# A change to a kernel

A Trainium2 kernel in raw Bass. Each change is traced through the code before it is run; then its result is given, and at the end why.

## The inputs

From the reference program:

~~~python
kernel_name = 'mk_gnn_preln_d4_gnn_r8_78c9fd'
~~~

The reference program's inputs, by name, type and shape:

~~~text
x: float32 [6250, 64]
src: int32 [206250]
dst: int32 [206250]
edge_type_16: int32 [206250]
edge_type_32: int32 [206250]
edge_weight: float32 [206250]
L1_gnn_beta: float32 [2]
L2_gnn_weight: float32 [16, 64, 64]
L3_gnn_basis: float32 [30, 64, 64]
L3_gnn_coeff: float32 [32, 30]
L3_gnn_self_weight: float32 [64, 64]
L3_gnn_bias: float32 [64]
~~~

## The kernel

This version passes the check below. Parts that the changes do not touch are left out, as marked.

~~~python
import concourse.bass as bass
from concourse import mybir
from contextlib import ExitStack
F32 = mybir.dt.float32
BF16 = mybir.dt.bfloat16
I32 = mybir.dt.int32
ALU = mybir.AluOpType
ACT = mybir.ActivationFunctionType
AX = mybir.AxisListType.X
P = 128
ITEMS = 6
RING = 6
LONG = 12
PART = 3
CREDIT = 16
D = 64
ROW = D + 1
FIELDS = 6
# ... lines 19 to 24 stand in the diff
    def __init__(self, nodes, edges, rel_a, rel_b, bases):
        self.nodes, self.edges = nodes, edges
        self.rel_a, self.rel_b, self.bases = rel_a, rel_b, bases
        self.blocks = -(-nodes // P)
        self.last = nodes - (self.blocks - 1) * P
        self.lanes, self.cols = P, -(-edges // P)
        self.full, self.rest = edges // self.cols, edges % self.cols
        self.stage = max(c for c in range(1, 27) if self.cols % (2 * c) == 0)
        self.stages = self.cols // (2 * self.stage)
        ends = [min(3, self.stages), min(8, self.stages)]
        while ends[-1] < self.stages:
# ... lines 36 to 42 stand in the diff
        self.items = self.groups * ITEMS
        self.banks = -(-self.blocks // PER_BANK)
        assert self.blocks == self.banks * PER_BANK and self.banks < 8
# ... lines 46 to 48 left out
    def __init__(self, rnd, slot, ring=RING):
        self.turn, self.part = rnd, slot // RING
        self.rnd = rnd * (ring // RING) + self.part if ring > RING else rnd
        self.slot = slot % RING
        self.two, self.three = slot % 2, slot % 3
        self.g = rnd * ring + slot
def gnn_program(nc, x, src, dst, type_a, type_b, weight, beta, w_a, basis, coeff, w_self, bias, out):
    pl = Plan(x.shape[0], src.shape[0], w_a.shape[0], coeff.shape[0], basis.shape[0])
    NB, LANES, COLS, NI, NG = pl.blocks, pl.lanes, pl.cols, pl.items, pl.groups
    CH = pl.stage
# ... lines 59 to 61 left out
    bins_dst = scratch("bins_dst", (P * NI, FIELDS), I32)
# ... lines 63 to 66 left out
    CHUNK = RING * ITEMS * P
    FULL_TURNS = NI // P
    locals_ = scratch("locals_", ((FULL_TURNS + 1) * P * P,), BF16)
    ctx = ExitStack()
    with ctx:
        def sb(name, shape, dt=F32):
            return ctx.enter_context(nc.sbuf_tensor(name, shape, dt))
        def sem(name):
            return ctx.enter_context(nc.semaphore(name))
        WCOLS = (pl.rel_a + pl.rel_b + 1) * D
# ... lines 77 to 85 stand in the diff
        src_c, dst_c, typ_c = zcol(0, I32), zcol(1, I32), zcol(2, I32)
        wgt_c, pos_c, tmp_c, run_c = zcol(3), zcol(5), zcol(6), zcol(7)
        bin_c, hot_c = zcol(4, BF16)[:, 0:COLS], zcol(4, BF16)[:, COLS:2 * COLS]
        tmp_i, run_i = zcol(6, I32), zcol(7, I32)
        out_w, in_w, key_f, out_exp = zcol(5), zcol(7), zcol(4), zcol(3)
# ... lines 91 to 99 stand in the diff
        pdi = pd[:, 0:NI * FIELDS].rearrange("p (n f) -> p n f", f=FIELDS)
        pdf = pd[:, 0:NI * FIELDS].bitcast(F32).rearrange("p (n f) -> p n f", f=FIELDS)
        basis_sb = pd[0:pl.bases, 0:D * D].bitcast(F32)
# ... lines 103 to 116 left out
        msg = Z[:, o:o + 2 * ITEMS * ROW].rearrange("p (s j f) -> p s j f", s=2, j=ITEMS)
        o = 2 * NB * D
        hot_32 = Z[:, o:o + 2 * ITEMS * P].rearrange("p (s j e) -> p s j e", s=2, j=ITEMS)
        o += 2 * ITEMS * P
        hot_f = Z[:, o:o + 2 * ITEMS * P].rearrange("p (s j n) -> p s j n", s=2, j=ITEMS)
# ... lines 122 to 131 stand in the diff
        msg_d = pay_d[:, o:o + 3 * ITEMS * ROW].bitcast(F32).rearrange("p (s j f) -> p s j f", s=3, j=ITEMS)
        assert o <= NB * ROW and o + 3 * ITEMS * ROW <= NB * (ROW + D)
        stg = pay_d[:, NB * ROW:NB * ROW + 8 * 512].bitcast(F32).rearrange("p (s c) -> p s c", s=8)
        w_f32 = Z[:, 2 * NB * D:2 * NB * D + WCOLS]
        w_parts = weights[:, 0:3 * WCOLS // 2].bitcast(BF16).rearrange("p (k c) -> p k c", k=3)
        WIDE = 512
        CHUNKS = -(-NI // WIDE)
        iota = sb("iota", [P, WIDE])
# ... lines 140 to 143 left out
        before = sb("before", [P, P])
        ones = sb("ones", [P, P])
        ones_b = sb("ones_b", [P, P], BF16)
        zeros = sb("zeros", [P, P])
# ... lines 148 to 160 left out
        wide = sb("wide", [1, 1], I32)
        guard = sb("guard", [P, 1])
        node_no = sb("node_no", [P, 2])
# ... lines 164 to 172 stand in the diff
        local_t = hot_t.rearrange("p s j e -> p (s j e)")[:, 0:(FULL_TURNS + 1) * P].rearrange("p (c l) -> p c l", l=P)
        less_ident_b = sb("less_ident_b", [P, P], BF16)
        less_lane = sb("less_lane", [P, 1])
# ... lines 176 to 183 stand in the diff
        keep = sb("keep", [P, RING, ITEMS])
        reached = hot_t[0:NB, :, :, :].rearrange("p s j n -> p (s j n)")
        shifted = sb("shifted", [P, 2, ITEMS])
        run_max = sb("run_max", [P, NB])
        out_sum = sb("out_sum", [P, NB])
        col_a = sb("col_a", [P, NB])
        col_b = sb("col_b", [P, NB])
        col_c = sb("col_c", [P, NB])
        h_parts = sb("h_parts", [P, 2, 4 * D], BF16)
        h_rest = sb("h_rest", [P, 2, D])
# ... lines 194 to 206 stand in the diff
        loaded_dst, loaded_src, loaded_w, loaded_types = sem("loaded_dst"), sem("loaded_src"), sem("loaded_w"), sem("loaded_types")
        loaded_basis, loaded_small = sem("loaded_basis"), sem("loaded_small")
        iota_made, consts_made = sem("iota_made"), sem("consts_made")
        relw_made, relw_kept, relw_stored = sem("relw_made"), sem("relw_kept"), sem("relw_stored")
        pads_made, pads_stored = sem("pads_made"), sem("pads_stored")
# ... lines 212 to 215 left out
        staged = [sem("staged0"), sem("staged1")]
        scattered = [sem("scattered0"), sem("scattered1")]
        scatters_started = sem("scatters_started")
        bins_loaded_d = sem("bins_loaded_d")
# ... lines 220 to 226 stand in the diff
        dve_step = sem("dve_step")
        dve_asks_act, act_answers = sem("dve_asks_act"), sem("act_answers")
# ... lines 229 to 233 left out
        blk_turned, ht_kept = sem("blk_turned"), sem("ht_kept")
# ... lines 235 to 238 left out
        idx_ready = sem("idx_ready")
        gathers_started = sem("gathers_started")
        gathered = [sem(f"gathered{s}") for s in range(RING)]
        local_turned, local_kept, local_stored = sem("local_turned"), sem("local_kept"), sem("local_stored")
# ... lines 243 to 248 stand in the diff
        msg_made, summed, added, part_added = sem("msg_made"), sem("summed"), sem("added"), sem("part_added")
        def done(n):
            return n + 1 + CREDIT
        EDGE, AGNN, PLAIN = "edge", "agnn", "plain"
        class Pass:
            def __init__(self, kind, every, gather, own, column=0, table=None):
# ... lines 255 to 260 left out
                self.local = pdf[:, :, 1]
            def gathers(self, at):
                return self.nth * -(-(NG - at.slot) // RING) + at.rnd
# ... lines 264 to 273 stand in the diff
            return one.with_bounds(min_val=0, max_val=(pl.banks - 1) * 512 + (PER_BANK - 1) * ROW)
        def run_pass(eng, steps, table=None, wanted=0, count=NG, ring=RING):
            low, high = min(o for o, _ in steps), max(o for o, _ in steps)
            first = -low
            rounds = (count - high - first) // ring
            def read(start, n):
# ... lines 280 to 286 stand in the diff
                known = read(base, n) if table is not None and n > 0 else ()
                for i in turns:
                    for off, step in steps:
                        g = i + off
                        if 0 <= g < count:
                            at = At(g // ring, g % ring, ring)
                            if table is not None and off == wanted:
                                at.known = known[(g - base) * table[1]:(g - base + 1) * table[1]]
                            step(at)
            edge(range(-high, first))
            with eng.Fori(0, rounds) as t:
                for k in range(ring):
                    if table is not None and k % PART == 0:
                        known = read(t * ring + (first + k + wanted), PART)
                    for off, step in steps:
                        g = first + k + off
                        at = At(t + g // ring, g % ring, ring)
                        if table is not None and off == wanted:
                            at.known = known[k % PART * table[1]:(k % PART + 1) * table[1]]
                        step(at)
            rest = range(first + ring * rounds, count - low)
            for i in range(0, len(rest), PART):
                edge(rest[i:i + PART])
# ... lines 310 to 313 left out
        def bank(k, at, c):
# ... lines 315 to 319 left out
        def copy_piece(eng, copy, k, at, c):
            slot = at.slot * PER[k] + c
# ... lines 322 to 327 stand in the diff
        LOCAL_TURNS = -(-(FULL_TURNS + (NI % P > 0)) // 4)
        LOCAL_STORES = 16 * (1 + (NI % P > 0))
# ... lines 330 to 334 left out
        def _(sp):
# ... lines 336 to 360 left out
            for part, end in enumerate(pl.ends):
                sp.wait_ge(pay_ready, part + 1)
# ... lines 363 to 366 left out
                with sp.Fori(0, end - first) as t:
                    for s in range(2):
                        sp.wait_ge(scattered[s], (t + first) * (16 * CH))
# ... lines 370 to 375 stand in the diff
            if NI % P:
                sp.dma_start(locals_[FULL_TURNS * P * P:NI * P].rearrange("(n l) -> n l", l=P),
                             local_t[0:NI % P, FULL_TURNS, :]).then_inc(local_stored, 16)
            sp.wait_ge(local_stored, LOCAL_STORES)
            def chunk(own, c, s, size):
                sp.wait_ge(pen_made, done(own + (c - 1) * RING - 1))
                sp.dma_start(local_row[:, s, 0:size], locals_[bass.ds(c * CHUNK, size)].unsqueeze(0).to_broadcast([P, size])).then_inc(local_loaded[s], 16)
# ... lines 383 to 409 left out
        def _(pool):
# ... lines 411 to 418 left out
            g.memset(pdf[:, :, 1], -1.0)
            g.memset(pdf[:, :, 2:4], 0.0)
# ... lines 421 to 434 stand in the diff
                def fetch(at):
                    n = ps_.gather + at.g
                    u = at.g + (ps_.gather if ps_.scaled else ps_.every)
                    pool.wait_ge(idx_ready, done(n))
                    pool.wait_ge(used, done(u - RING))
                    pool.sem_inc(gathers_started, 1)
                    for j in range(ITEMS):
                        nc.gpsimd.indirect_dma_start(
                            rows[:, at.slot, j, 0:width], None, ps_.table,
                            bass.IndirectOffsetOnAxis(ap=idx[:, at.slot, j:j + 1], axis=0)).then_inc(gathered[at.slot], 16)
# ... lines 445 to 448 left out
            for k, ps_ in enumerate(p_plain):
                for slot in range(2 * PER[k]):
                    pool.wait_ge(chunk_stored[slot], 16 * (stores_before(k, slot) + blocks_of(slot // PER[k])) + 1)
# ... lines 452 to 458 stand in the diff
            nc.scalar.activation(paydf[:, :, 3], tmp_c, ACT.Exp, scale=0.5)
            nc.scalar.activation(out_exp, out_w, ACT.Exp).then_inc(exps_made, 1)
            for k in range(8):
                act.wait_ge(relw_made, k + 1)
                nc.scalar.copy(relw_sb[:, k * 512:(k + 1) * 512], pbig[0:pl.rel_b, k % 4, :]).then_inc(relw_kept, 1)
# ... lines 464 to 468 left out
            def work(ps_):
# ... lines 470 to 478 left out
                def narrow_hots(at):
                    act.wait_ge(pen_made, done(own + at.g))
                    act.wait_ge(edge_max, done(own + at.g - RING))
                    nc.scalar.activation(hot_t[:, at.slot, :, :].rearrange("p j e -> p (j e)"), pen_t[:, at.slot, :], ACT.Relu,
                                         bias=ones[:, 0:1], scale=-1.0 / BIG).then_inc(hot_t_made, 1)
                def wide_hots(at):
                    act.wait_ge(dst_rows, done(own + at.g - 2))
                    nc.scalar.activation(hot_32[:, at.two, :, :].rearrange("p j e -> p (j e)"), pen_t[:, at.slot, :], ACT.Relu,
                                         bias=ones[:, 0:1], scale=-1.0 / BIG).then_inc(hot_32_made, 1)
# ... lines 488 to 494 stand in the diff
                def factors(at):
                    act.wait_ge(fallen, done(own + at.g))
                    act.wait_ge(added, done(own + at.g - RING))
                    nc.scalar.activation(keep[:, at.slot, :], fall[:, at.two, :], ACT.Exp, scale=-1.0).then_inc(keep_made, 1)
                def scores_rounded(at):
                    act.wait_ge(spread, done(own + at.g - 2))
                    act.wait_ge(scored, done(own + at.g))
                    nc.scalar.copy(score_b[:, at.two, :], score[:, at.three, :]).then_inc(scored_b, 1)
                steps = []
# ... lines 504 to 558 left out
            work(p_plain[0])
            build(1)
# ... lines 561 to 567 stand in the diff
            def link(ins):
                steps[0] += 1
                ins.then_inc(dve_step, 1)
                dve.wait_ge(dve_step, steps[0])
# ... lines 572 to 613 left out
            is_wide = nc.values_load_multi_w_load_instructions(
                wide[0:1, 0:1], engines=[dve.engine], min_val=0, max_val=1,
                skip_runtime_bounds_check_because="the result of a comparison")[1][0]
# ... lines 617 to 701 left out
            for c in range(CHUNKS):
                link(v.tensor_scalar(first_col[:, c:c + 1], p_col[0:NB, 0:1], float(-c * WIDE), None, ALU.add))
                n = min(WIDE, NI - c * WIDE)
                last = v.tensor_scalar(reached[:, c * WIDE:c * WIDE + n], iota[0:NB, 0:n], first_col[:, c:c + 1], None, ALU.is_ge)
            last.then_inc(reached_made, 1)
# ... lines 707 to 723 stand in the diff
            link(v.tensor_scalar(tmp_i, src_c, 7, None, ALU.arith_shift_right))
# ... lines 725 to 743 stand in the diff
            def layer_norm():
                link(v.reduce_sum(col_a[:, :], x_sb[:, :, :], AX))
                link(v.tensor_scalar(col_a[:, :], col_a[:, :], 1.0 / D, None, ALU.mult))
# ... lines 747 to 757 left out
            def over(col, a):
                return col[:, BANKED[a]].unsqueeze(2).to_broadcast([P, PER_BANK, D])
            def norm_begun(a):
                x_a, h_a, col = x_sb[:, BANKED[a], :], h_sb[:, BANKED[a], :], col_a[:, BANKED[a]]
# ... lines 762 to 767 left out
            def norm_ended(a, answer):
                h_a, col = h_sb[:, BANKED[a], :], col_a[:, BANKED[a]]
# ... lines 770 to 772 left out
            def table_begun(a):
                h_a, col = h_sb[:, BANKED[a], :], col_b[:, BANKED[a]]
                link(v.tensor_tensor(sq_7, h_a, h_a, ALU.mult))
                return asking(v.reduce_sum(col, sq_7, AX))
            def table_ended(k, a, answer):
                h_a, col = h_sb[:, BANKED[a], :], col_b[:, BANKED[a]]
                dve.wait_ge(act_answers, answer)
                link(v.tensor_scalar(col, col, NORM_EPS, None, ALU.max))
# ... lines 781 to 809 stand in the diff
                    v.tensor_tensor(prod[:, at.two, :, :], rows[:, at.slot, :, 0:D], p_row[:, at.two, :, :],
                                    ALU.mult).then_inc(multiplied, 1)
                def dot_products(at):
                    dve.wait_ge(multiplied, done(ps_.own + at.g))
                    v.reduce_sum(dot[:, at.two, :], prod[:, at.two, :, :], AX).then_inc(dotted, 1)
                def scores(at):
                    dve.wait_ge(dotted, done(ps_.own + at.g))
                    v.tensor_tensor(score[:, at.three, :], dot[:, at.two, :], rows[:, at.slot, :, D], ALU.mult).then_inc(scored, 1)
# ... lines 818 to 824 stand in the diff
                def new_maxima(at):
                    o = at.slot * ITEMS
                    dve.wait_ge(group_max, done(own + at.g))
                    v.tensor_tensor_scan(run[:, o:o + ITEMS], items(fresh, at), gmax[:, at.two, :], run_at(at, -1),
                                         ALU.add, ALU.max).then_inc(max_made, 1)
                def rises(at):
                    o = at.slot * ITEMS
                    dve.wait_ge(max_made, done(own + at.g))
                    if at.slot == 0:
                        v.tensor_tensor(rise[:, at.three, 0:1], run_at(at, -1), run_at(at, 0), ALU.subtract)
                        v.tensor_tensor(rise[:, at.three, 1:ITEMS], run[:, o:o + ITEMS - 1], run[:, o + 1:o + ITEMS],
                                        ALU.subtract).then_inc(risen, 1)
                    else:
                        v.tensor_tensor(rise[:, at.three, :], run[:, o - 1:o + ITEMS - 1], run[:, o:o + ITEMS],
                                        ALU.subtract).then_inc(risen, 1)
                def less_maxima(at):
                    dve.wait_ge(edge_max, done(own + at.g))
                    v.tensor_tensor(shifted[:, at.two, :], score[:, at.three, :], p_max[:, 0:ITEMS], ALU.subtract).then_inc(shift_made, 1)
# ... lines 843 to 853 stand in the diff
                def sum_of(j):
                    def one_sum(at):
                        if j == 0:
                            dve.wait_ge(summed, done(e + at.g))
                            dve.wait_ge(keep_made, done(own + at.g))
# ... lines 859 to 865 stand in the diff
                    return one_sum
                if ps_.kind == PLAIN:
                    run_pass(dve, [(1, one_hots)])
                elif ps_.kind == EDGE:
                    run_pass(dve, [(1, one_hots), (0, messages)])
                else:
# ... lines 872 to 878 stand in the diff
                    dve.wait_ge(sums_closed, own // NG + 1)
            def build(k):
                def split(at):
                    n, two = k * NB + at.g, at.slot
# ... lines 883 to 931 left out
            v.tensor_tensor(tab_0, h_sb[:, :, :], bc(col_a[:, :]), ALU.mult).then_inc(table_made, 1)
            dve.wait_ge(bins_loaded_d, 16)
            for b in range(LOCAL_TURNS):
                dve.wait_ge(local_turned, b + 1)
                whole = min(4, FULL_TURNS - 4 * b)
                last = v.tensor_copy(local_t[:, 4 * b:4 * b + whole, :], p_sum[:, 0:whole * P].rearrange("p (c l) -> p c l", l=P)) if whole else None
# ... lines 938 to 943 stand in the diff
            for a in range(pl.banks + 3):
                if a < pl.banks:
                    edge_root[a] = asking(v.tensor_scalar(col_c[:, BANKED[a]], sums_7[:, a, :, D], 1e-30, None, ALU.max))
# ... lines 947 to 971 left out
            v.memset(rows[:, :, :, D], 1.0).then_inc(ones_set, 1)
# ... lines 973 to 978 stand in the diff
            link(v.tensor_tensor(by_bank(sq), sums_7[:, :, :, 0:D], by_bank(bc(col_a[:, :])), ALU.mult))
            v.tensor_tensor(x_sb[:, :, :], x_sb[:, :, :], sq, ALU.add).then_inc(out_made, 1)
        @block.tensor
        def _(pe):
            for s in (dst_rows, spread, edge_max, summed, blk_turned, self_made, *chunk_made):
                pe.sem_inc(s, CREDIT)
            mm = nc.tensor.matmul
            pe.wait_ge(consts_made, 1)
            pe.wait_ge(extremes_made, 1)
            for k in range(2):
                last = mm(p_max[0:1, k * P:(k + 1) * P], extremes[:, k:k + 1], ident[:, :], start=True, stop=True)
# ... lines 990 to 992 left out
            is_wide = nc.values_load_multi_w_load_instructions(
                wide[0:1, 0:1], engines=[pe.engine], min_val=0, max_val=1,
                skip_runtime_bounds_check_because="the result of a comparison")[1][0]
# ... lines 996 to 1011 left out
            mm(p_cnt[:, 64:64 + NB], ones[0:LANES, :], lane_bin[0:LANES, :], start=True, stop=True).then_inc(offsets_made, 1)
            pe.wait_ge(first_made, 1)
            mm(p_col[0:NB, 0:1], bin_first[0:1, :], ones[0:1, 0:1], start=True, stop=True).then_inc(first_col_made, 1)
            pe.wait_ge(reached_made, 1)
            for c in range(CHUNKS):
# ... lines 1017 to 1049 stand in the diff
                def maxima_of_edges(at):
                    pe.wait_ge(hot_t_made, done(own + at.g))
                    pe.wait_ge(shift_made, done(own + at.g - 1))
                    pe.wait_ge(max_made, done(own + at.g))
                    for j in range(ITEMS):
                        k = at.slot * ITEMS + j
                        last = mm(p_max[:, j:j + 1], hot_t[:, at.slot, j, :], run[:, k:k + 1], start=True, stop=True)
                    last.then_inc(edge_max, 1)
                def sums_per_item(at):
# ... lines 1059 to 1064 stand in the diff
                    last.then_inc(summed, 1)
                def sums_per_node(at):
                    pe.wait_ge(hot_f_direct, done(own + at.g))
                    if ps_.scaled:
                        pe.wait_ge(msg_made, done(ps_.gather + at.g))
                    else:
                        pe.wait_ge(gathered[at.slot], (ps_.gathers(at) + 1) * (16 * ITEMS))
                    for j in range(ITEMS):
                        given = msg_d[:, at.three, j, :] if ps_.scaled else rows[:, at.slot, j, :]
                        last = mm(node_sums[:, bass.ds(place_at(at, j), ROW)], hot_d[:, at.three, j, :], given, start=False, stop=False)
# ... lines 1075 to 1081 stand in the diff
                    for a in range(pl.banks):
                        mm(ps[:, a, :], zeros_b[0:1, 0:P], zeros_b[0:1, :], start=True, stop=False)
                    run_pass(pe, [(0, sums_per_node)], places, 0)
                    for a in range(pl.banks):
                        last = mm(ps[:, a, :], zeros_b[0:1, 0:P], zeros_b[0:1, :], start=False, stop=True)
                    last.then_inc(sums_closed, 1)
            def build(k):
                first_col_of = (0, pl.rel_a * D)[k]
                def turn_blocks(at):
                    pe.wait_ge(blk_split, done(k * NB + at.g))
                    for q in range(2):
                        last = nc.tensor.transpose(p_turn[:, at.slot, q * P:(q + 1) * P], h_parts[:, at.slot, q * P:(q + 1) * P], ident_b[:, :])
                    last.then_inc(blk_turned, 1)
                def product(to, at, col, n):
                    for part, q in enumerate((0, 0, 1)):
                        last = mm(to, ht[:, at.slot, q * P:(q + 1) * P], w_parts[:, part, col:col + n],
# ... lines 1098 to 1112 left out
            for b in range(LOCAL_TURNS):
                if b:
                    pe.wait_ge(local_kept, b)
                for c in range(4 * b, min(4 * b + 4, FULL_TURNS + (NI % P > 0))):
                    n = min(P, NI - c * P)
                    last = nc.tensor.transpose(p_sum[0:n, c % 4 * P:(c % 4 + 1) * P], pdf[:, c * P:c * P + n, 1], ident[:, :])
# ... lines 1119 to 1147 left out
~~~

## The check

Each version is built for the chip and then run in the instruction-level simulator with its race detector on. The run must end, and the outputs must be finite and agree with the reference within bounds. A version can fail by a data race, a semaphore race, a deadlock, NaN or inf, wrong values, a read of memory that it has not written, or a refusal by the build. The simulator fills memory that was never written with NaN and refuses most reads of bytes that still belong to an earlier tile.

## Change 1, to the kernel above

~~~diff
--- before.py
+++ after.py
@@ -19,6 +19,7 @@
 PER_BANK = 7
 BIG = float(2 ** 100)
 LN_EPS = 1e-5
+TURNS = 4
 NORM_EPS = 1e-12
 RANGE = 40.0
 class Plan:
@@ -36,7 +37,7 @@
             ends.append(min(ends[-1] + 12, self.stages))
         self.ends = sorted(set(ends))
         assert self.ends[0] > 1
-        self.piece = max(c for c in range(1, 7) if self.cols % c == 0)
+        self.piece = max(c for c in range(1, 14) if self.cols % c == 0)
         slots = self.lanes * self.cols
         most = (slots + self.blocks * (P - 1)) // P
         self.groups = -(-most // ITEMS)
@@ -77,9 +78,10 @@
         ZW = max(8 * COLS, 2 * NB * D + NB * ROW + (RING + 2) * ITEMS * ROW,
                  2 * NB * D + WCOLS)
         Z = sb("Z", [P, ZW])
-        pay_d = sb("pay_d", [P, max(COLS * (FIELDS + 1), NB * ROW + max(NB * D + CHUNK, 8 * 512))], I32)
+        SPAN = (pl.banks - 1) * 512 + PER_BANK * ROW
+        pay_d = sb("pay_d", [P, max(COLS * (FIELDS + 1), 2 * SPAN + CHUNK, NB * ROW + 8 * 512)], I32)
         PC = pl.piece
-        weights = sb("weights", [P, max(3 * WCOLS // 2, COLS + 2 * PC * (P + NB))])
+        weights = sb("weights", [P, max(3 * WCOLS // 2, COLS)])
         pd = sb("pd", [P, max(NI * FIELDS, 2 * D * D)], I32)
         def zcol(k, dt=F32):
             return Z[0:LANES, k * COLS:(k + 1) * COLS].bitcast(dt) if dt != F32 else Z[0:LANES, k * COLS:(k + 1) * COLS]
@@ -91,9 +93,13 @@
         payd = pay_d[0:LANES, 0:COLS * (FIELDS + 1)].rearrange("p (c f) -> p c f", f=FIELDS + 1)
         paydf = pay_d[0:LANES, 0:COLS * (FIELDS + 1)].bitcast(F32).rearrange("p (c f) -> p c f", f=FIELDS + 1)
         typ_b = weights[0:LANES, 0:COLS].bitcast(I32)
-        o = COLS + 2 * PC * P
-        low_hot = weights[0:LANES, COLS:o].rearrange("p (s c n) -> p s c n", s=2, c=PC)
-        high_exp = weights[0:LANES, o:o + 2 * PC * NB].rearrange("p (s c n) -> p s c n", s=2, c=PC)
+        o = TURNS * (PC * P // 2)
+        low_hot = pd[:, 0:o].bitcast(BF16).rearrange("p (s c n) -> p s c n", s=TURNS, c=PC)
+        even = PC * 3 * NB + PC * 3 * NB % 2
+        parted = pd[:, o:o + TURNS * even // 2].bitcast(BF16).rearrange("p (s m) -> p s m", s=TURNS)
+        o += TURNS * even // 2
+        assert o + 2 * PC * NB <= NI * FIELDS
+        exp_3 = Z[:, COLS:COLS + 3 * COLS // 2].bitcast(BF16).rearrange("p (k c) -> p k c", k=3)
         low_c, high_c = hot_c, bin_c
         item_tmp = Z[:, 6 * COLS:6 * COLS + NI]
         slot_d = sb("slot_d", [P, 2, CH, FIELDS + 1], I32)
@@ -122,10 +128,9 @@
         assert 4 * ITEMS * P <= NB * ROW
         pen_t = Z[:, NB * D:NB * D + RING * ITEMS * P // 2].bitcast(BF16).rearrange("p (s c) -> p s c", s=RING)
         assert RING * ITEMS * P // 2 <= NB * D
-        acc = pay_d[:, 0:NB * ROW].bitcast(F32).rearrange("p (b f) -> p b f", f=ROW)
-        o = NB * ROW
-        unit = pay_d[:, o:o + NB * D].bitcast(F32).rearrange("p (b f) -> p b f", f=D)
-        o += NB * D
+        acc = pay_d[:, 0:SPAN].bitcast(F32)
+        unit = pay_d[:, SPAN:2 * SPAN].bitcast(F32)
+        o = 2 * SPAN
         local_row = pay_d[:, o:o + CHUNK].bitcast(BF16).rearrange("p (s c) -> p s c", s=2)
         o = 3 * ITEMS * P
         hot_d = pay_d[:, 0:o].bitcast(F32).rearrange("p (s j n) -> p s j n", s=3, j=ITEMS)
@@ -164,9 +169,9 @@
         cand = sb("cand", [P, P])
         node_max = sb("node_max", [P, P])
         block_max = sb("block_max", [P, 1])
-        block_of, place_of = Z[0:1, COLS:COLS + NI].bitcast(I32), Z[32:33, COLS:COLS + NI].bitcast(I32)
-        packs = sb("packs", [33, NI // 2], I32)
-        blocks, places = (packs[0:1, 0:NI // 3], ITEMS // 3), (packs[32:33, 0:NI // 2], ITEMS // 2)
+        place_of = Z[0:1, COLS:COLS + NI].bitcast(I32)
+        packs = sb("packs", [1, NI // 2], I32)
+        places = packs[0:1, 0:NI // 2], ITEMS // 2
         fresh = sb("fresh", [P, NI])
         idx = sb("idx", [P, RING, ITEMS], I32)
         hot_t = sb("hot_t", [P, RING, ITEMS, P], BF16)
@@ -176,8 +181,6 @@
         score = sb("score", [P, 3, ITEMS])
         score_b = sb("score_b", [P, 2, ITEMS], BF16)
         prod = sb("prod", [P, 2, ITEMS, D])
-        dot = sb("dot", [P, 2, ITEMS])
-        gmax = sb("gmax", [P, 2, ITEMS])
         run = sb("run", [P, RING * ITEMS], BF16)
         rise = sb("rise", [P, 3, ITEMS])
         fall = sb("fall", [P, 2, ITEMS])
@@ -194,13 +197,22 @@
         ht = sb("ht", [P, 2, 2 * P], BF16)
         ps = ctx.enter_context(nc.psum_tensor("ps", [P, 8, 512], F32))
         pbig, prow, p_max, p_sum = ps[:, 0:4, :], ps[:, 4:6, :], ps[:, 6, :], ps[:, 7, :]
-        p_v = pbig.rearrange("p (s a) c -> p s a c", s=2)
+        p_v = pbig[:, 0:2, :]
+        numbers_2, numbers_7 = ps[:, 2, 0:P], ps[:, 7, 0:P]
+        dot = ps[:, 2, P:P + 2 * ITEMS].rearrange("p (s j) -> p s j", s=2)
+        gmax = ps[:, 2, P + 2 * ITEMS:P + 4 * ITEMS].rearrange("p (s j) -> p s j", s=2)
+        p_factor = ps[:, 7, P:P + 3 * ITEMS].rearrange("p (s j) -> p s j", s=3)
+        p_exp = ps[:, 3, 0:2 * ITEMS].rearrange("p (s j) -> p s j", s=2)
         HALF = ITEMS // 2
         p_row = prow[:, :, 0:ITEMS * D].rearrange("p s (j f) -> p s j f", j=ITEMS)
         p_items = p_sum
+        high_hot = pbig.rearrange("p (s a) c -> p s (a c)", s=2)[:, :, 0:PC * NB].rearrange("p s (c b) -> p s c b", c=PC)
+        iota_ps = ps[:, 6, 0:P]
         node_sums = ps[:, 0:pl.banks, :].rearrange("p a c -> p (a c)")
         sums_7 = ps[:, 0:pl.banks, 0:PER_BANK * ROW].rearrange("p a (b f) -> p a b f", f=ROW)
         block_ps = pbig.rearrange("p a c -> p (a c)")
+        def banked(a, width, bank):
+            return a[:, bank * 512:bank * 512 + PER_BANK * ROW].rearrange("p (b f) -> p b f", f=ROW)[:, :, 0:width]
         def by_bank(a):
             return a.rearrange("p (a b) f -> p a b f", b=PER_BANK)
         p_cnt, p_col, p_turn = prow[:, 0, :], prow[:, 1, :], prow[:, :, 0:P].bitcast(BF16)
@@ -220,7 +232,8 @@
         x_cleared, x_loaded = sem("x_cleared"), sem("x_loaded")
         extremes_made, extremes_turned, wide_made, guard_spread = sem("extremes_made"), sem("extremes_turned"), sem("wide_made"), sem("guard_spread")
         less_guard, exps_made, tails_made = sem("less_guard"), sem("exps_made"), sem("tails_made")
-        high_made, piece_made, piece_used, out_summed = sem("high_made"), sem("piece_made"), sem("piece_used"), sem("out_summed")
+        exps_split, high_made, piece_made, piece_used, out_summed = sem("exps_split"), sem("high_made"), sem("piece_made"), sem("piece_used"), sem("out_summed")
+        iota_spread = sem("iota_spread")
         wide_set, masked, joined, numbered, reduced = sem("wide_set"), sem("masked"), sem("joined"), sem("numbered"), sem("reduced")
         cand_made, cand_turned, block_max_made, node_max_spread, node_max_kept = sem("cand_made"), sem("cand_turned"), sem("block_max_made"), sem("node_max_spread"), sem("node_max_kept")
         taken, numbered_2, lessened = sem("taken"), sem("numbered_2"), sem("lessened")
@@ -243,6 +256,7 @@
         local_loaded = [sem("local_loaded0"), sem("local_loaded1")]
         hot_t_made, hot_32_made, pen_made, fallen = sem("hot_t_made"), sem("hot_32_made"), sem("pen_made"), sem("fallen")
         hot_f_made, hot_f_direct = sem("hot_f_made"), sem("hot_f_direct")
+        factor_kept, mass_made = sem("factor_kept"), sem("mass_made")
         dst_rows, multiplied, dotted, scored, scored_b = sem("dst_rows"), sem("multiplied"), sem("dotted"), sem("scored"), sem("scored_b")
         spread, group_max, max_made, risen = sem("spread"), sem("group_max"), sem("max_made"), sem("risen")
         keep_made, edge_max, shift_made, exp_made = sem("keep_made"), sem("edge_max"), sem("shift_made"), sem("exp_made")
@@ -264,10 +278,6 @@
         p_edge = Pass(EDGE, 0, 0, 0, 0, tables[0])
         p_agnn = [Pass(AGNN, 1, 1, 0, 0, tables[1]), Pass(AGNN, 2, 2, 1, 0, tables[2])]
         p_plain = [Pass(PLAIN, 3, 3, 1, 4, table_a), Pass(PLAIN, 4, 4, 2, 5, table_b)]
-        def block_at(at, j):
-            three = at.known[j // 3]
-            one = (three & 255, (three >> 8) & 255, three >> 16)[j % 3]
-            return one.with_bounds(min_val=0, max_val=NB - 1)
         def place_at(at, j):
             two = at.known[j // 2]
             one = (two & 4095, two >> 12)[j % 2]
@@ -280,7 +290,7 @@
                 per = table[1]
                 return nc.values_load_multi_w_load_instructions(
                     table[0][:, bass.ds(start * per, n * per)], engines=[eng.engine], min_val=0, max_val=2 ** 24 - 1,
-                    skip_runtime_bounds_check_because="numbers of blocks or places in PSUM, packed")[1]
+                    skip_runtime_bounds_check_because="places of blocks, packed")[1]
             def edge(turns):
                 base = max(turns.start + wanted, 0)
                 n = min(turns.stop - 1 + wanted, count - 1) - base + 1
@@ -322,6 +332,9 @@
             eng.wait_ge(chunk_made[c], done(CB[k][c] + at.g))
             eng.wait_ge(chunk_stored[slot], (stores_before(k, slot) + at.rnd) * 16 + 1)
             copy(stg[:, slot, :], pbig[:, bank(k, at, c), :]).then_inc(chunk_kept[c], 1)
+        FREE = 2 * pl.stages // 5 + 1
+        PACE = COLS // PC // (pl.stages - FREE)
+        assert (pl.stages - FREE - 1) * PACE + PACE // 2 < COLS // PC
         BANKED = [slice(a * PER_BANK, (a + 1) * PER_BANK) for a in range(pl.banks)]
         def table_stores(k):
             return 16 * (1 + k * pl.banks)
@@ -370,6 +383,7 @@
                         stage(t + first, s)
             for s in range(2):
                 sp.wait_ge(scattered[s], pl.stages * 16 * CH)
+            sp.wait_ge(out_summed, 1)
             sp.dma_start(pd[:, 0:NI * FIELDS], bins_dst.rearrange("(p n) f -> p (n f)", p=P)).then_inc(bins_loaded_d, 16)
             sp.wait_ge(local_kept, LOCAL_TURNS)
             sp.dma_start(locals_[0:FULL_TURNS * P * P].rearrange("(c n l) -> n c l", n=P, l=P), local_t[:, 0:FULL_TURNS, :]).then_inc(local_stored, 16)
@@ -421,14 +435,20 @@
             g.memset(pdi[:, :, 4], pl.nodes * pl.rel_a)
             g.memset(pdi[:, :, 5], pl.nodes * pl.rel_b).then_inc(pads_made, 1)
             pool.wait_ge(pads_stored, 16)
-            with pool.Fori(0, pl.stages) as t:
+            def scatter(n, s):
+                pool.wait_ge(staged[s], (n + 1) * 16)
+                pool.sem_inc(scatters_started, 1)
+                for c in range(CH):
+                    nc.gpsimd.indirect_dma_start(
+                        bins_dst, bass.IndirectOffsetOnAxis(ap=slot_d[0:LANES, s, c, FIELDS:FIELDS + 1], axis=0),
+                        slot_d[0:LANES, s, c, 0:FIELDS], None).then_inc(scattered[s], 16)
+            with pool.Fori(0, FREE) as t:
                 for s in range(2):
-                    pool.wait_ge(staged[s], (t + 1) * 16)
-                    pool.sem_inc(scatters_started, 1)
-                    for c in range(CH):
-                        nc.gpsimd.indirect_dma_start(
-                            bins_dst, bass.IndirectOffsetOnAxis(ap=slot_d[0:LANES, s, c, FIELDS:FIELDS + 1], axis=0),
-                            slot_d[0:LANES, s, c, 0:FIELDS], None).then_inc(scattered[s], 16)
+                    scatter(t, s)
+            with pool.Fori(0, pl.stages - FREE) as t:
+                for s in range(2):
+                    pool.wait_ge(piece_used, t * PACE + (TURNS + 1 + s * (PACE // 2)))
+                    scatter(t + FREE, s)
             def gather(ps_):
                 used = msg_made if ps_.scaled else summed
                 width = ROW if ps_.softmax else D
@@ -452,7 +472,7 @@
                 gather(ps_)
         @block.scalar
         def _(act):
-            for s in (idx_ready, hot_t_made, hot_32_made, pen_made, fallen, scored_b, keep_made, exp_made, ht_kept):
+            for s in (idx_ready, hot_t_made, hot_32_made, pen_made, fallen, scored_b, keep_made, exp_made, mass_made, ht_kept):
                 act.sem_inc(s, CREDIT)
             act.wait_ge(less_guard, 1)
             nc.scalar.activation(paydf[:, :, 2], in_w, ACT.Exp)
@@ -488,7 +508,8 @@
                 def exponentials(at):
                     act.wait_ge(shift_made, done(own + at.g))
                     act.wait_ge(summed, done(e + at.g - 2))
-                    nc.scalar.activation(msg[:, at.two, :, D], shifted[:, at.two, :], ACT.Exp).then_inc(exp_made, 1)
+                    nc.scalar.activation(p_exp[:, at.two, :], shifted[:, at.two, :], ACT.Exp).then_inc(exp_made, 1)
+                    nc.scalar.activation(msg[:, at.two, :, D], shifted[:, at.two, :], ACT.Exp).then_inc(mass_made, 1)
                 def falls(at):
                     act.wait_ge(risen, done(own + at.g))
                     nc.scalar.activation(fall[:, at.two, :], rise[:, at.three, :], ACT.Relu, scale=-1.0).then_inc(fallen, 1)
@@ -561,7 +582,7 @@
             work(p_plain[1])
         @block.vector
         def _(dve):
-            for s in (hot_f_made, hot_f_direct, multiplied, dotted, scored, group_max, max_made, risen,
+            for s in (factor_kept, hot_f_made, hot_f_direct, multiplied, dotted, scored, group_max, max_made, risen,
                       shift_made, msg_made, added, blk_high, blk_less, blk_mid, blk_split, self_added):
                 dve.sem_inc(s, CREDIT)
             steps = [0]
@@ -707,17 +728,13 @@
             dve.wait_ge(block_made, 1)
             link(v.tensor_copy(item_tmp, block_ps[:, 0:NI]))
             link(v.tensor_tensor(fresh[:, 1:NI], item_tmp[:, 1:NI], item_tmp[:, 0:NI - 1], ALU.not_equal))
-            v.tensor_scalar(block_of, block_ps[0:1, 0:NI], -1.0, None, ALU.add)
-            link(v.tensor_scalar(place_of, block_ps[32:33, 0:NI], -1.0, 37.0, ALU.add, ALU.mult))
+            link(v.tensor_scalar(place_of, block_ps[0:1, 0:NI], -1.0, 37.0, ALU.add, ALU.mult))
             link(v.tensor_scalar(place_of, place_of, 8, None, ALU.arith_shift_right))
             link(v.tensor_scalar(place_of, place_of, float(512 - PER_BANK * ROW), float(-ROW), ALU.mult, ALU.add))
-            link(v.scalar_tensor_tensor(out=place_of, in0=block_ps[32:33, 0:NI], scalar=float(ROW), in1=place_of,
+            link(v.scalar_tensor_tensor(out=place_of, in0=block_ps[0:1, 0:NI], scalar=float(ROW), in1=place_of,
                                         op0=ALU.mult, op1=ALU.add))
-            by_3 = block_of.rearrange("p (n k) -> p n k", k=3)
             by_2 = place_of.rearrange("p (n k) -> p n k", k=2)
-            link(v.scalar_tensor_tensor(out=blocks[0], in0=by_3[:, :, 1], scalar=256.0, in1=by_3[:, :, 0], op0=ALU.mult, op1=ALU.add))
             v.scalar_tensor_tensor(out=places[0], in0=by_2[:, :, 1], scalar=4096.0, in1=by_2[:, :, 0], op0=ALU.mult, op1=ALU.add)
-            link(v.scalar_tensor_tensor(out=blocks[0], in0=by_3[:, :, 2], scalar=65536.0, in1=blocks[0], op0=ALU.mult, op1=ALU.add))
             v.memset(fresh[:, 0:1], -BIG)
             link(v.tensor_scalar(fresh[:, 1:NI], fresh[:, 1:NI], -BIG, None, ALU.mult))
             v.engine_nop().then_inc(blocks_ready, 1)
@@ -725,19 +742,30 @@
             link(v.tensor_copy(high_c, tmp_i))
             link(v.tensor_scalar(tmp_i, src_c, 127, None, ALU.bitwise_and))
             link(v.tensor_copy(low_c, tmp_i))
+            rest = tmp_i.bitcast(F32)
+            link(v.tensor_copy(exp_3[:, 0, :], out_exp))
+            link(v.tensor_tensor(rest, out_exp, exp_3[:, 0, :], ALU.subtract))
+            link(v.tensor_copy(exp_3[:, 1, :], rest))
+            link(v.tensor_tensor(exp_3[:, 2, :], rest, exp_3[:, 1, :], ALU.subtract))
+            dve.wait_ge(pads_stored, 16)
+            dve.wait_ge(iota_spread, 1)
             def piece(at):
                 cols = bass.ds(at.g * PC, PC)
                 dve.wait_ge(piece_used, at.g + 1)
-                v.tensor_tensor(high_exp[:, at.slot, :, :], iota[0:LANES, 0:NB].unsqueeze(1).to_broadcast([LANES, PC, NB]),
-                                high_c[:, cols].unsqueeze(2).to_broadcast([LANES, PC, NB]), ALU.is_equal).then_inc(high_made, 1)
-                v.tensor_tensor(low_hot[:, at.slot, :, :], iota[0:LANES, 0:P].unsqueeze(1).to_broadcast([LANES, PC, P]),
-                                low_c[:, cols].unsqueeze(2).to_broadcast([LANES, PC, P]), ALU.is_equal)
+                v.tensor_tensor(high_hot[:, at.two, :, :], iota_ps[:, 0:NB].unsqueeze(1).to_broadcast([P, PC, NB]),
+                                high_c[:, cols].unsqueeze(2).to_broadcast([P, PC, NB]), ALU.is_equal).then_inc(high_made, 1)
+                v.tensor_tensor(low_hot[:, at.slot, :, :], iota_ps[:, 0:P].unsqueeze(1).to_broadcast([P, PC, P]),
+                                low_c[:, cols].unsqueeze(2).to_broadcast([P, PC, P]), ALU.is_equal)
                 dve.wait_ge(high_made, at.g + 1)
-                v.tensor_tensor(high_exp[:, at.slot, :, :], high_exp[:, at.slot, :, :],
-                                out_exp[:, cols].unsqueeze(2).to_broadcast([LANES, PC, NB]), ALU.mult).then_inc(piece_made, 1)
-            run_pass(dve, [(0, piece)], count=COLS // PC, ring=2)
+                v.tensor_tensor(parted[:, at.slot, 0:PC * 3 * NB].rearrange("p (c k b) -> p c k b", c=PC, k=3),
+                                high_hot[:, at.two, :, :].unsqueeze(2).to_broadcast([P, PC, 3, NB]),
+                                exp_3[:, :, cols].rearrange("p k c -> p c k").unsqueeze(3).to_broadcast([P, PC, 3, NB]),
+                                ALU.mult).then_inc(piece_made, 1)
+            run_pass(dve, [(0, piece)], count=COLS // PC, ring=TURNS)
             dve.wait_ge(out_summed, 1)
             link(v.tensor_copy(out_sum[:, :], p_sum[:, 0:NB]))
+            for k in range(1, 3):
+                link(v.tensor_tensor(out_sum[:, :], p_sum[:, k * NB:(k + 1) * NB], out_sum[:, :], ALU.add))
             v.memset(x_sb[:, :, :], 0.0).then_inc(x_cleared, 1)
             def bc(col, n=D):
                 return col.unsqueeze(2).to_broadcast([P, NB, n])
@@ -781,29 +809,32 @@
                 link(v.reciprocal(col, col))
                 v.tensor_scalar(tab[:, BANKED[a], D], col, beta_sb[:, k:k + 1], None, ALU.mult)
                 v.tensor_copy(tab[:, BANKED[a], 0:D], h_a).then_inc(table_made, 1)
-                link(v.tensor_tensor(unit[:, BANKED[a], :], h_a, over(col_b, a), ALU.mult))
+                link(v.tensor_tensor(banked(unit, D, a), h_a, over(col_b, a), ALU.mult))
             def sums_normed(a):
-                of_bank, col = acc[:, BANKED[a], :], col_a[:, BANKED[a]]
+                of_bank, col = banked(acc, ROW, a), col_a[:, BANKED[a]]
                 link(v.tensor_scalar(col, of_bank[:, :, D], 1e-30, None, ALU.max))
                 link(v.reciprocal(col, col))
                 link(v.scalar_tensor_tensor(out=h_sb[:, BANKED[a], :], in0=of_bank[:, :, 0:D], scalar=0.0, in1=over(col_a, a),
                                             op0=ALU.max, op1=ALU.mult))
             def clear_sums():
                 v.memset(run[:, :], -BIG)
-                link(v.memset(acc[:, :, :], 0.0))
+                link(v.memset(acc[:, :], 0.0))
             def work(ps_):
                 e, own = ps_.every, ps_.own
+                link(v.tensor_copy(numbers_2 if ps_.softmax else numbers_7, iota[:, 0:P]))
                 def items(a, at):
                     return a[:, bass.ds(at.g * ITEMS, ITEMS)]
                 def one_hots(at):
                     nodes = items(ps_.local, at).unsqueeze(2).to_broadcast([P, ITEMS, P])
-                    every = iota[:, 0:P].unsqueeze(1).to_broadcast([P, ITEMS, P])
+                    every = (numbers_2 if ps_.softmax else numbers_7).unsqueeze(1).to_broadcast([P, ITEMS, P])
                     if ps_.softmax:
                         dve.wait_ge(summed, done(e + at.g - 2))
                         v.tensor_tensor(hot_f[:, at.two, :, :], every, nodes, ALU.is_equal).then_inc(hot_f_made, 1)
                     else:
                         dve.wait_ge(summed, done(e + at.g - 3))
                         v.tensor_tensor(hot_d[:, at.three, :, :], every, nodes, ALU.is_equal).then_inc(hot_f_direct, 1)
+                    if ps_.kind == EDGE:
+                        v.tensor_copy(p_factor[:, at.three, :], items(pdf[:, :, 3], at)).then_inc(factor_kept, 1)
                 def multiply(at):
                     dve.wait_ge(gathered[at.slot], (ps_.gathers(at) + 1) * (16 * ITEMS))
                     dve.wait_ge(dst_rows, done(ps_.own + at.g))
@@ -818,7 +849,7 @@
                 def group_maxima(at):
                     dve.wait_ge(spread, done(own + at.g))
                     v.reduce_max(gmax[:, at.two, :].rearrange("p (a j) -> p a j", a=2),
-                                 p_v[:, at.two, :, 0:HALF * P].rearrange("p a (j e) -> p a j e", j=HALF), AX).then_inc(group_max, 1)
+                                 p_v[:, :, 0:HALF * P].rearrange("p a (j e) -> p a j e", j=HALF), AX).then_inc(group_max, 1)
                 def run_at(at, k):
                     k = (at.slot * ITEMS + k) % (RING * ITEMS)
                     return run[:, k:k + 1]
@@ -843,11 +874,12 @@
                 def messages(at):
                     if ps_.softmax:
                         dve.wait_ge(exp_made, done(own + at.g))
-                        to, factor = msg[:, at.two, :, :], msg[:, at.two, :, D]
+                        to, factor = msg[:, at.two, :, :], p_exp[:, at.two, :]
                     else:
                         dve.wait_ge(gathered[at.slot], (ps_.gathers(at) + 1) * (16 * ITEMS))
                         dve.wait_ge(summed, done(e + at.g - 3))
-                        to, factor = msg_d[:, at.three, :, :], items(pdf[:, :, 3], at)
+                        to, factor = msg_d[:, at.three, :, :], p_factor[:, at.three, :]
+                        dve.wait_ge(factor_kept, done(at.g))
                         v.tensor_copy(to[:, :, D], items(pdf[:, :, 2], at))
                     v.tensor_tensor(to[:, :, 0:D], rows[:, at.slot, :, 0:D],
                                     factor.unsqueeze(2).to_broadcast([P, ITEMS, D]), ALU.mult).then_inc(msg_made, 1)
@@ -859,7 +891,7 @@
                             dve.wait_ge(added, done(own + at.g - 1))
                         else:
                             dve.wait_ge(part_added, (own + at.g) * (ITEMS - 1) + j)
-                        of_block = acc[:, bass.ds(block_at(at, j), 1), :].rearrange("p b f -> p (b f)")
+                        of_block = acc[:, bass.ds(place_at(at, j), ROW)]
                         v.scalar_tensor_tensor(out=of_block, in0=of_block, scalar=keep[:, at.slot, j:j + 1],
                                                in1=p_items[:, j * ROW:(j + 1) * ROW], op0=ALU.mult,
                                                op1=ALU.add).then_inc(added if j == ITEMS - 1 else part_added, 1)
@@ -872,7 +904,7 @@
                     dve.wait_ge(table_stored, table_stores(own // NG + 1))
                     steps = [(0, multiply), (0, dot_products), (0, scores), (-1, group_maxima), (-1, new_maxima), (-1, rises),
                              (-1, one_hots), (-1, less_maxima)] + [(-2, sum_of(j)) for j in range(ITEMS)] + [(-1, messages)]
-                    run_pass(dve, steps, blocks, -2)
+                    run_pass(dve, steps, places, -2)
                 if ps_.softmax:
                     dve.wait_ge(added, done(own + NG - 1))
                 else:
@@ -938,6 +970,7 @@
                 if NI % P and whole < 4:
                     last = v.tensor_copy(local_t[0:NI % P, FULL_TURNS, :], p_sum[0:NI % P, whole * P:(whole + 1) * P])
                 last.then_inc(local_kept, 1)
+            dve.wait_ge(local_kept, LOCAL_TURNS)
             work(p_edge)
             dve.wait_ge(loaded_small, 32)
             edge_root, norm_root, table_root = {}, {}, {}
@@ -973,6 +1006,7 @@
             work(p_plain[0])
             link(v.tensor_tensor(by_bank(x_sb), by_bank(x_sb), sums_7[:, :, :, 0:D], ALU.add))
             build(1)
+            dve.wait_ge(self_added, done(NB - 1))
             work(p_plain[1])
             link(v.tensor_scalar(by_bank(col_a[:, :].unsqueeze(2)), sums_7[:, :, :, D:ROW], 1.0, None, ALU.max))
             link(v.reciprocal(col_a[:, :], col_a[:, :]))
@@ -1017,33 +1051,35 @@
                 n = min(WIDE, NI - c * WIDE)
                 last = mm(pbig[:, c, 0:n], ones_b[0:NB, :], reached[:, c * WIDE:c * WIDE + n], start=True, stop=True)
             last.then_inc(block_made, 1)
-            pe.sem_inc(piece_used, 2)
-            mm(p_sum[:, 0:NB], ones[:, :], zeros[:, 0:NB], start=True, stop=False)
+            pe.sem_inc(piece_used, TURNS)
+            mm(iota_ps, ones[0:1, :], iota[0:1, 0:P], start=True, stop=True).then_inc(iota_spread, 1)
+            mm(p_sum[:, 0:3 * NB], zeros[0:1, :], iota[0:1, 0:3 * NB], start=True, stop=False)
             def sum_piece(at):
                 pe.wait_ge(piece_made, at.g + 1)
                 for c in range(PC):
-                    last = mm(p_sum[:, 0:NB], low_hot[:, at.slot, c, :], high_exp[:, at.slot, c, :], start=False, stop=False)
+                    last = mm(p_sum[:, 0:3 * NB], low_hot[:, at.slot, c, :], parted[:, at.slot, c * 3 * NB:(c + 1) * 3 * NB],
+                              start=False, stop=False)
                 last.then_inc(piece_used, 1)
-            run_pass(pe, [(0, sum_piece)], count=COLS // PC, ring=2)
-            mm(p_sum[:, 0:NB], ones[:, :], zeros[:, 0:NB], start=False, stop=True).then_inc(out_summed, 1)
+            run_pass(pe, [(0, sum_piece)], count=COLS // PC, ring=TURNS)
+            mm(p_sum[:, 0:3 * NB], zeros[0:1, :], iota[0:1, 0:3 * NB], start=False, stop=True).then_inc(out_summed, 1)
             def work(ps_):
                 e, own = ps_.every, ps_.own
                 def rows_of_destinations(at):
                     pe.wait_ge(hot_32_made, done(own + at.g))
                     pe.wait_ge(multiplied, done(own + at.g - 2))
                     for j in range(ITEMS):
-                        of_block = unit[:, bass.ds(block_at(at, j), 1), :].rearrange("p b f -> p (b f)")
+                        of_block = unit[:, bass.ds(place_at(at, j), D)]
                         last = mm(p_row[:, at.two, j, :], hot_32[:, at.two, j, :], of_block, start=True, stop=True)
                     last.then_inc(dst_rows, 1)
                 def spread_scores(at):
                     pe.wait_ge(pen_made, done(own + at.g))
-                    pe.wait_ge(group_max, done(own + at.g - 2))
+                    pe.wait_ge(group_max, done(own + at.g - 1))
                     pe.wait_ge(scored_b, done(own + at.g))
                     for a in range(2):
-                        mm(p_v[:, at.two, a, 0:HALF * P], less_ident_b[:, :], pen_t[:, at.slot, a * HALF * P:(a + 1) * HALF * P],
+                        mm(p_v[:, a, 0:HALF * P], less_ident_b[:, :], pen_t[:, at.slot, a * HALF * P:(a + 1) * HALF * P],
                            start=True, stop=False)
                         for j in range(HALF):
-                            last = mm(p_v[:, at.two, a, j * P:(j + 1) * P],
+                            last = mm(p_v[:, a, j * P:(j + 1) * P],
                                       score_b[:, at.two, a * HALF + j:a * HALF + j + 1].to_broadcast([P, P]),
                                       ident_b[:, :], start=False, stop=j == HALF - 1)
                     last.then_inc(spread, 1)
@@ -1059,6 +1095,7 @@
                     pe.wait_ge(added, done(own + at.g - 1))
                     pe.wait_ge(hot_f_made, done(own + at.g))
                     pe.wait_ge(msg_made, done(ps_.gather + at.g))
+                    pe.wait_ge(mass_made, done(own + at.g))
                     for j in range(ITEMS):
                         last = mm(p_items[:, j * ROW:(j + 1) * ROW], hot_f[:, at.two, j, :], msg[:, at.two, j, :],
                                   start=True, stop=True)
@@ -1075,7 +1112,7 @@
                     last.then_inc(summed, 1)
                 if ps_.softmax:
                     run_pass(pe, [(-2, sums_per_item), (-1, maxima_of_edges), (0, spread_scores), (2, rows_of_destinations)],
-                             blocks, 2)
+                             places, 2)
                 else:
                     if ps_.kind == PLAIN:
                         pe.wait_ge(ones_set, 1)
~~~

### Trace

1. Inventory.
- `TURNS = 4`; `piece` cap raised to 13.
- `pay_d` holds `acc` and `unit` with a 512 stride per bank (`SPAN`), then `local_row`.
- `low_hot` and `parted` move to `pd` as bf16; `exp_3` lies in Z columns 1 and 2.
- `blocks` is gone; `places` sits on partition 0.
- `dot`, `gmax` and `numbers_2` go to PSUM bank 2, `p_exp` to bank 3, `numbers_7` and `p_factor` to bank 7; `p_v` is single in banks 0-1; `high_hot` is in banks 0-3, `iota_ps` in bank 6.
- `factor_kept`, `mass_made`, `iota_spread` and `exps_split` are new.
- Scatters are paced by `piece_used`; the SP waits for `out_summed`; DVE gains waits on `local_kept` and `self_added`.
- The sum of `out_exp` has three parts.

2. Ring of pieces. PE gives `sem_inc(piece_used, TURNS)`, so 4. Pieces 0 to 3 need 1 to 4 and pass. Piece 4 needs 5, which is piece 0 consumed; it reuses slot 0. Piece g needs g+1 = 4 + (g-3), so pieces through g-4 are consumed. `At(g // 4, g % 4, 4)` gives g back, also in the leftover turns. `high_hot` has two slots, read and written by DVE alone in queue order, with `high_made` between write and read.

3. Shapes of the piece. `parted` is (c k b) with 3·NB values for each c; the matmul slices `c * 3 * NB` in the same order. The sum stays in bank 7 with 3·NB columns. NB is a multiple of 7 and at most 49, so 147 columns at most. `high_hot` takes PC·NB, at most 637 of 1024. Output in PSUM is fp32, a legal write. Each DVE operation has one PSUM tensor input: `iota_ps` with `high_c` or `low_c`, then `high_hot` with `exp_3`. The Trainium skill's PSUM page sets that limit at one.

4. Start of the sum. `mm(p_sum[:, 0:3 * NB], zeros[0:1, :], iota[0:1, ...], start=True)` writes 0·iota = 0 in all 128 partitions and sets the bits; later matmuls add. `iota_ps` is in bank 6, so its start flag does not touch bank 7. Three bf16 parts (value, remainder, remainder) keep about 24 bits, and DVE adds the three sums one PSUM input at a time.

5. Who owns the bytes of `pd`? Pads are read from it by a DMA; `dve.wait_ge(pads_stored, 16)` precedes the first `low_hot` write. The bins are loaded over it only after `sp.wait_ge(out_summed, 1)`, when PE has read every piece. `basis_sb` also lies there; the pad memsets cover the same bytes, and their order against it stands in lines left out.

6. `exp_3` covers Z from COLS to 2.5·COLS, formerly dst and type. The former `block_of` and `place_of` already ran over column 1 on two partitions at this stage. The last reader of `typ_c` is not printed. `place_of` is read by the packing operation many DVE operations earlier. `rest` reuses `tmp_i` after the linked copy into `low_c`. Nothing printed shows an overlap with live data.

7. Can pacing deadlock? The last wait is (stages-FREE-1)·PACE + 5 + PACE//2. The final `piece_used` is 4 + COLS//PC. The printed assert makes the first at most the second. Pieces wait on `pads_stored`, `iota_spread` and earlier pieces; pads are stored before scattering starts. No printed wait of a piece depends on a scatter, and the `bins_loaded_d` wait comes after the pieces. Only PE raises `piece_used`, so several waiters do no harm.

8. Places. b·37>>8 gives b//7 for b up to 48 (48·37 = 1776, 6). The result is 57·bank + 65·b = 512·bank + 65·(b mod 7). The largest is (banks-1)·512 + 390, and adding ROW reaches exactly SPAN. `banked` uses the same offsets for `acc` and `unit`. Six banks give at most 2950, below 4096 for the packing; seven give 3462. DVE reads three registers per group with offset -2, and `known` is sliced by `table[1]` = 3. The pack is complete before `blocks_ready`, and later links follow it on the DVE queue.

9. `stg` starts at NB·ROW, and `acc` now reaches SPAN, (banks-1)·57 words farther. Could a staged chunk overwrite sums still read? A chunk needs its block split, made by DVE after `h_sb` exists; the loop around `sums_normed` is left out. If DVE norms all banks before `build`, queue order closes this. The printed lines give no counterexample.

10. Softmax pass, PE against DVE. `spread_scores(g)` now waits for `group_max` of g-1. PE issues `maxima_of_edges(g-1)` before it, and that already needs `max_made(g-1)`, hence `group_max(g-1)`. No cycle, and banks 0-1 are free when rewritten. PE writes banks 0, 1, 4, 5, 6, 7; bank 2 holds DVE data only.

11. Bank 3: ACT writes `p_exp(g+1)` after `shift_made(g+1)`. DVE order is `less_maxima(g)`, sums, `messages(g)`, then `less_maxima(g+1)`. The ScalarE and VectorE queues are strict FIFO by the skill's PSUM page, so the bank-3 read of g is over before ACT writes g+1. `messages(g)` waits for `exp_made(g)`. Column D of `msg` is covered by PE's wait on `mass_made`, credited 16 and counted like `exp_made`. ACT's `summed(g-2)` wait guards the slot.

12. `dot`, `gmax`: reductions write fp32 PSUM. `scores` takes `dot` with SBUF rows; the scan takes SBUF `fresh` with `gmax`; `messages` takes rows with `p_exp`. One PSUM tensor each.

13. Edge and plain passes. `node_sums` uses banks up to banks-1, at most 6; `numbers_7` and `p_factor` are in bank 7, touched by DVE only. Before the edge pass, the local transposes in bank 7 are finished, since DVE waits `local_turned` and now `local_kept`. `p_factor(g)` is written in `one_hots` one turn ahead, `factor_kept` has its credit, and `done(at.g)` matches. Before the second plain pass, `self_added` closes the self products.

14. The PE's first local transpose into bank 7 against DVE's read of `out_sum`, now three operations: the guarding wait stands in lines left out. Those operations precede `x_cleared` and all the norm work in DVE's order.

15. Space: `pay_d` grows by about 2(banks-1)·57 words at most, under 3 KiB, while `dot` and `gmax` go. Growth is small.

16. Weighing: no printed line gives a certain fault. The riskiest access is ACT's `p_exp` in bank 3 beside DVE's read; `shift_made` after `messages` closes it. The residue is in hidden lines: `stg` over the tail of `acc`, and dead Z columns. The forecast is a pass.

Verdict before the run: it passes the check (chance of passing: 77 in 100).

### Result

The version failed with a data race.

~~~text
RaceCondition: Single-core race (core 0)
READ(pay_d) without proper synchronization with prior op WRITE(pay_d) which is Activation instruction #5418, but this READ is only synchronized with Activation instructions through #5417.
Prior Instruction I-3830 : ACT TensorCopy wait:S[chunk_stored0]>=257 out=[dt.float32@pay_d_set+3185:[[11662, 128], [1, 512]]] in=[dt.float32@ps_set:[[4096, 128], [1, 512]]]  update:S[chunk_kept0]++1
Current Instruction I-8979 : DVE TensorScalarPtr out=[dt.float32@col_a_set+42:[[49, 128], [1, 7]]] in=[dt.float32@pay_d_set+3136:[[11662, 128], [65, 7]], 0.000000000000000000000000000001] op0=AluOpType.max reverse0=False op1=AluOpType.bypass reverse1=False apply_transpose=False is_tensor_scalar_addr=False is_scalar_tensor_tensor=False is_tensor_tensor_scan=False negate_second_output=False  update:S[dve_step]++1
~~~

## Trying a fix

The message has DVE instruction I-8979 read column D of `acc` for bank 6: 3136 = 6·512 + 64, with `col_a` at 42. The earlier write is I-3830, ACT's `copy_piece` into `stg` slot 0, words 3185 to 3696. With NB = 49, `stg` still begins at NB·ROW = 3185, where the packed `acc` ended. The change spaces `acc` by bank, so its last bank takes words 3072 to 3526 and 342 of them now lie under `stg`. The wait value 257 is 16·16 + 1, likely block 32 of the first build, so chunks are likely staged before bank 6 is normed. A wait would hold that overlap back against this order; a repair can separate the bytes. Starting `stg` at `SPAN` does so, and the size term needs the same base.

~~~diff
--- before.py
+++ after.py
@@ -80,5 +80,5 @@
         Z = sb("Z", [P, ZW])
         SPAN = (pl.banks - 1) * 512 + PER_BANK * ROW
-        pay_d = sb("pay_d", [P, max(COLS * (FIELDS + 1), 2 * SPAN + CHUNK, NB * ROW + 8 * 512)], I32)
+        pay_d = sb("pay_d", [P, max(COLS * (FIELDS + 1), 2 * SPAN + CHUNK, SPAN + 8 * 512)], I32)
         PC = pl.piece
         weights = sb("weights", [P, max(3 * WCOLS // 2, COLS)])
@@ -137,5 +137,5 @@
         msg_d = pay_d[:, o:o + 3 * ITEMS * ROW].bitcast(F32).rearrange("p (s j f) -> p s j f", s=3, j=ITEMS)
         assert o <= NB * ROW and o + 3 * ITEMS * ROW <= NB * (ROW + D)
-        stg = pay_d[:, NB * ROW:NB * ROW + 8 * 512].bitcast(F32).rearrange("p (s c) -> p s c", s=8)
+        stg = pay_d[:, SPAN:SPAN + 8 * 512].bitcast(F32).rearrange("p (s c) -> p s c", s=8)
         w_f32 = Z[:, 2 * NB * D:2 * NB * D + WCOLS]
         w_parts = weights[:, 0:3 * WCOLS // 2].bitcast(BF16).rearrange("p (k c) -> p k c", k=3)
~~~

`stg` takes words 3527 to 7622, clear of `acc`, which ends at 3526. The row stays 11662 words, so no space is added. `stg` still lies over `unit` and the start of `local_row`, as it did in the passing kernel, and over fewer words of `local_row` than there. Those uses should be over before the first chunk. The remaining risk is a second fault in the builds or plain passes, which the stopped run did not finish checking. Chance of passing: 80 in 100.

The patched version passed the check.

The run, made only in the simulator, confirms that moving `stg` to `SPAN` cures the race; nothing of the change is given up. "the size term needs the same base" is false: `CHUNK` is 4608, above 8·512, so `2 * SPAN + CHUNK` already covers it. That hunk was not tested alone. Block 32, the early staging and the ended uses of `unit` and `local_row` were guesses at left-out lines. The assert on `msg_d` still names the old `NB * (ROW + D)`.

## Why change 1 failed

The rule comes from the message: a read of SBUF by one engine has to be ordered after another engine's earlier write of those bytes. Here a wait in that direction alone would make the read return the staged chunk; the read of `acc` needs its own data, so it must come before the copy or use other bytes. Before the change, disjoint words protected the pair. `copy_piece` prints waits on `chunk_made` and `chunk_stored` only, and neither says that DVE has finished with `acc`. A chip would be harmed too: the copy can replace softmax sums, and the Trainium skill's architecture page calls unsynced concurrent access a real hazard.

The trace in hindsight. Step 9 reached the place and measured the reach correctly as (banks-1)·57 = 342 words, then let it go with "If DVE norms all banks before `build`, queue order closes this." That condition was assumed, and the message shows that queue order does not close this for bank 6: the copy came before the read.

The printed code warned against it. `sums_normed(a)` works on one bank, the loop that calls it is not printed, and `copy_piece` names no semaphore for `acc`. The step should have asked what replaced the lost separation of the bytes.

Step 15 does not undercount: `COLS * (FIELDS + 1)`, 11284, already set the old size, so `pay_d` grows from 11284 to 11662, which is 378 words or 1512 bytes, within its 684 words at most. Its "under 3 KiB" still holds. Step 16 named the `p_exp` access as riskiest, above an overlap already computed; the patched version passes with that access unchanged.

To carry over. When a change widens one view of a shared buffer, recompute the ends of every other view with a fixed start there. Where two formerly disjoint views on different engines now overlap, show a chain of waits that puts the last use of the old data before the write of the new, or move one of them.
